# Quantised transformer layers with self-attention, masked cross-attention and a two-group attention

A Trainium2 kernel in raw Bass, and a series of changes to it. Each change is traced through the code, then its result is given.

Two loops over layers and batches run on five engine programs that are ordered only by semaphores. In each attention Tensor computes scores into PSUM banks 0 to 3 and the products with `vhead` into bank 6, and Scalar takes exponentials and copies bank 6 to `oT` in `copy_out`. Tensor then transposes `oT` into bank 7 in `turn_out`, and Vector divides by the row sums in `normalise`. Pool refills the two halves of `vhead` alternately, and some semaphores start with preset increments so that the first uses of a double buffer need not wait. In the second loop an output stage passes pairs of tiles through `fin[j]`, a transpose into `ps`, `finT[j]` and a matmul.

## The inputs

The reference program's inputs, by name, type and shape:

~~~text
x: float32 [2, 1024, 288]
ctx_1152: float32 [2, 154, 288]
mask_BxSxS2_ff0: float32 [2, 1024, 154]
L0_xattn_ln1_g: float32 [288]
L0_xattn_ln1_b: float32 [288]
L0_xattn_wq1: float32 [288, 288]
L0_xattn_bq1: float32 [288]
L0_xattn_wk1: float32 [288, 288]
L0_xattn_bk1: float32 [288]
L0_xattn_wv1: float32 [288, 288]
L0_xattn_bv1: float32 [288]
L0_xattn_wo1: float32 [288, 288]
L0_xattn_bo1: float32 [288]
L0_xattn_ln2_g: float32 [288]
L0_xattn_ln2_b: float32 [288]
L0_xattn_wq2: float32 [288, 288]
L0_xattn_bq2: float32 [288]
L0_xattn_wk2: float32 [288, 288]
L0_xattn_bk2: float32 [288]
L0_xattn_wv2: float32 [288, 288]
L0_xattn_bv2: float32 [288]
L0_xattn_wo2: float32 [288, 288]
L0_xattn_bo2: float32 [288]
L0_xattn_ln3_g: float32 [288]
L0_xattn_ln3_b: float32 [288]
L0_xattn_wfc1: float32 [1152, 288]
L0_xattn_bfc1: float32 [1152]
L0_xattn_wfc2: float32 [288, 1152]
L0_xattn_bfc2: float32 [288]
L1_xattn_ln1_g: float32 [288]
L1_xattn_ln1_b: float32 [288]
L1_xattn_wq1: float32 [288, 288]
L1_xattn_bq1: float32 [288]
L1_xattn_wk1: float32 [288, 288]
L1_xattn_bk1: float32 [288]
L1_xattn_wv1: float32 [288, 288]
L1_xattn_bv1: float32 [288]
L1_xattn_wo1: float32 [288, 288]
L1_xattn_bo1: float32 [288]
L1_xattn_ln2_g: float32 [288]
L1_xattn_ln2_b: float32 [288]
L1_xattn_wq2: float32 [288, 288]
L1_xattn_bq2: float32 [288]
L1_xattn_wk2: float32 [288, 288]
L1_xattn_bk2: float32 [288]
L1_xattn_wv2: float32 [288, 288]
L1_xattn_bv2: float32 [288]
L1_xattn_wo2: float32 [288, 288]
L1_xattn_bo2: float32 [288]
L1_xattn_ln3_g: float32 [288]
L1_xattn_ln3_b: float32 [288]
L1_xattn_wfc1: float32 [1152, 288]
L1_xattn_bfc1: float32 [1152]
L1_xattn_wfc2: float32 [288, 1152]
L1_xattn_bfc2: float32 [288]
L2_xattn_Wq: float32 [288, 288]
L2_xattn_Wk: float32 [288, 288]
L2_xattn_Wv: float32 [288, 288]
L2_xattn_Wo: float32 [288, 288]
L2_xattn_Wk_vip: float32 [288, 288]
L2_xattn_Wv_vip: float32 [288, 288]
L2_xattn_Wo_vip: float32 [288, 288]
L3_xattn_Wq: float32 [288, 288]
L3_xattn_Wk: float32 [288, 288]
L3_xattn_Wv: float32 [288, 288]
L3_xattn_Wo: float32 [288, 288]
L3_xattn_Wk_vip: float32 [288, 288]
L3_xattn_Wv_vip: float32 [288, 288]
L3_xattn_Wo_vip: float32 [288, 288]
~~~

## The kernel

This version passes the check below. Parts that the changes do not touch are left out, as marked.

~~~python
from contextlib import ExitStack
import concourse.bass as bass
from concourse import mybir
F32 = mybir.dt.float32
BF16 = mybir.dt.bfloat16
ALU = mybir.AluOpType
ACT = mybir.ActivationFunctionType
AX = mybir.AxisListType
P = 128
B, S, C = 2, 1024, 288
H, D = 16, 18
FF = 1152
S2 = 154
NVIP = 68
NT = S // P
KC = 96
CT = C // KC
FT = FF // KC
ZR = 9
KZ = KC + ZR
QKV = 3 * C
R1 = (QKV + 3 * C + FF) // KC
R2 = C // KC
O_WO, O_Q2, O_O2, O_F1, O_F2 = QKV, QKV + C, QKV + 2 * C, QKV + 3 * C, QKV + 3 * C + FF
OALL = O_F2 + C
MR = 4
SK = MR + 6 * D
VW = 32
MAGIC = 12582912.0
QSCALE = float(D) ** -0.5
def dims(ap, pattern, **sizes):
    return ap.rearrange(pattern, **sizes)
# ... lines 33 to 52 left out
class Stage:
    def __init__(self, name, sem):
# ... lines 55 to 66 left out
        self.in_ready = sem(f"{name}_in_ready")
        self.inT_ready = sem(f"{name}_inT_ready")
        self.inT_done = sem(f"{name}_inT_done")
def xattn_stack(nc, x, ctxT, mask, maskT, wrows, wfc2, bias, lng, lnb, wkvT, bkv, w23T, out, scratch):
    with ExitStack() as ctx:
        def sb(name, shape, dt=F32):
            return ctx.enter_context(nc.sbuf_tensor(name, shape, dt))
        def sem(name):
            return ctx.enter_context(nc.semaphore(name))
# ... lines 76 to 84 left out
        arena = sb("arena", [P, 2 * H * S // 2])
        qreg, kreg = arena[:, 0:H * S // 2], arena[:, H * S // 2:]
        qstk = dims(qreg.bitcast(BF16), "p (h s) -> p h s", h=H)
        kstk = dims(kreg.bitcast(BF16), "p (h s) -> p h s", h=H)
        values = sb("values", [P, NT, H, D + 1])
        values2 = sb("values2", [P, 2, H, D + 1])
# ... lines 91 to 93 left out
        q8T = dims(work[:, NT * C:NT * C + NT * CT * P // 2].bitcast(BF16), "p (t c n) -> p t c n", t=NT, c=CT)
        attn = sb("attn", [P, NT, C])[:, :, :]
        q8 = sb("q8", [P, NT, C + ZR], BF16)
        prod = sb("prod", [P, 2, QKV])
        stk = sb("stk", [P, 2, 2, H, SK], BF16)
        vhead = sb("vhead", [P, 2, NT, VW])
        oT = sb("oT", [P, 512])
        ident = sb("ident", [P, P], BF16)
        identf = sb("identf", [P, P])
        mx = sb("mx", [P, 2, NT, 2])
        m1 = sb("m1", [P, NT])
        mparts = sb("mparts", [P, 2, NT, MR], BF16)
        rec = sb("rec", [P, 2, NT])
        stats = sb("stats", [P, NT, 6])
        mv = sb("mv", [P, NT, 2])
        vpe = sb("vpe", [P, NT])
        rstd = sb("rstd", [P, NT])
        mhalf = sb("mhalf", [P, NT])
        magic = sb("magic", [P, 1])
        amax = sb("amax", [P, NT])
        sc = sb("sc", [P, NT])
        rs = sb("rs", [P, NT])
        qsum = sb("qsum", [P, NT])
        qres = sb("qres", [P, 2, NT])
        amax2 = sb("amax2", [P, 2])
# ... lines 119 to 122 left out
        RW = R1 + R2
        wstat = sb("wstat", [P, 8, RW])
        swT = sb("swT", [RW, KC])
        wst1 = dims(arena[0:KC, 0:R1 * C], "p (r c) -> p r c", r=R1)
        qw1 = dims(arena[0:KC, R1 * C:R1 * C + R1 * (C + ZR) // 2].bitcast(BF16), "p (r c) -> p r c", r=R1)
        o = R1 * C + R1 * (C + ZR) // 2
        qw2 = arena[0:KC, o:o + (R2 * (FF + ZR) + 1) // 2].bitcast(BF16)[:, 0:R2 * (FF + ZR)]
        qw2 = dims(qw2, "p (r c) -> p r c", r=R2)
        wst2 = dims(work[0:KC, 0:R2 * FF], "p (r c) -> p r c", r=R2)
        kstk2 = dims(kreg[:, 0:H * S2 // 2].bitcast(BF16), "p (h s) -> p h s", h=H)
        o = H * S2 // 2
        MK = S2 // 2
        maskT_sb = dims(kreg[0:MK, o:o + 2 * S], "p (k s) -> p k s", k=2)
        masked = dims(kreg[:, o:o + NT * S2], "p (t s) -> p t s", t=NT)
        o += 2 * S
        maskTp = dims(kreg[0:MK, o:o + 3 * S].bitcast(BF16), "p (k r s) -> p k r s", k=2, r=3)
        o += 3 * S
        mask_sb = dims(kreg[:, o:o + NT * S2], "p (t s) -> p t s", t=NT)
        o += NT * S2
        ctxT_sb = dims(kreg[0:KC, o:o + CT * S2], "p (c s) -> p c s", c=CT)
        attn_vip = dims(kreg[:, H * S2 // 2:H * S2 // 2 + NT * C], "p (t c) -> p t c", t=NT)
        wkv = dims(qreg[0:KC, 0:CT * 2 * C], "p (c o) -> p c o", c=CT)
        bkv_sb = qreg[:, CT * 2 * C:CT * 2 * C + 2 * C]
        ff = [arena[:, j * FF:(j + 1) * FF] for j in range(2)]
        o = 2 * FF
        FQ = (FF + ZR + 1) // 2
        ffq = [arena[:, o + j * FQ:o + (j + 1) * FQ].bitcast(BF16) for j in range(2)]
        o += 2 * FQ
        FP = FT * P // 2
# ... lines 152 to 154 left out
        ps = ctx.enter_context(nc.psum_tensor("ps", [P, 8, 512], F32))
        def bank(n, parts=P):
            return ps[0:parts, n, :]
        def bank_bf(n, parts=P):
            return ps[0:parts, n, :].bitcast(BF16)
        def heads_of(ap, copies):
            return dims(ap, "p (h d) -> p h d", h=H).unsqueeze(2).to_broadcast([ap.shape[0], H, copies, D])
        def stack_q(j, slot, copies):
            v = stk[:, j, 0, :, MR + slot * D:MR + (slot + copies) * D]
            return dims(v, "p h (r d) -> p h r d", r=copies)
        def stack_k(j, slot, copies, parts=P):
            v = stk[0:parts, j, 1, :, MR:SK]
            v = dims(v, "p h (r d) -> p h r d", r=6)
            return v[:, :, slot:slot + 2 * copies - 1:2, :]
        def stack_psum(first, width=P):
            v = dims(ps[0:SK, first:first + 2, :].bitcast(BF16), "p a (h n) -> p (a h) n", h=H // 2)
            return v[:, :, 0:width]
        consts_ready = sem("consts_ready")
        ident_ready = sem("ident_ready")
        x_loaded = sem("x_loaded")
# ... lines 175 to 205 left out
        ctx_begin = sem("ctx_begin")
        ctx_loaded = sem("ctx_loaded")
        x_final = sem("x_final")
        stored = sem("stored")
        kv = {k: {n: sem(f"{k}_{n}") for n in ("kv_begin", "kv_mm", "kv_stk", "kv_tr", "kv_done")}
              for k in ("cross", "vip")}
        st_qkv, st_q2, st_q3 = Stage("qkv", sem), Stage("q2", sem), Stage("q3", sem)
        st_out = Stage("out", sem)
        at_self = Attention("self", sem, [(t * P, P) for t in range(NT)], S, 1, 2)
        at_cross = Attention("cross", sem, [(0, MK), (MK, MK)], S2, 1, 1)
        at_vip = Attention("vip", sem, [(0, S2 - NVIP), (S2 - NVIP, NVIP)], S2, 2, 2)
        block = ctx.enter_context(nc.Block())
        passed = {e.engine.name: sem(f"passed_{e.engine.name}") for e in (nc.tensor, nc.vector, nc.gpsimd)}
        def stand(engine, semaphore, value):
            engine.wait_ge(semaphore, value)
            engine.sem_inc(passed[engine.engine.name], 1)
        @block.sync
        def _(sp):
            for b in range(B):
                sp.dma_start(xs[:, b], x[b].rearrange("(t p) c -> p t c", p=P)).then_inc(x_loaded, 16)
            with sp.Fori(0, 2) as l:
                sp.wait_ge(prep_begin, l + 1)
                sp.dma_start(wst1, wrows[l].rearrange("(r p) c -> p r c", p=KC)).then_inc(prep_loaded, 16)
                sp.dma_start(wst2, wfc2[l].rearrange("(r p) c -> p r c", p=KC)).then_inc(prep_loaded, 16)
                sp.dma_start(bias_row[:, :], bias[bass.ds(l, 1), :].partition_broadcast(P)).then_inc(prep_loaded, 16)
                sp.dma_start(dims(g_row[:, :, :], "p a c -> p (a c)"), lng[bass.ds(l, 1), :].partition_broadcast(P)).then_inc(prep_loaded, 16)
                sp.dma_start(dims(b_row[:, :, :], "p a c -> p (a c)"), lnb[bass.ds(l, 1), :].partition_broadcast(P)).then_inc(prep_loaded, 16)
                sp.wait_ge(swt_ready, l + 1)
                sp.dma_start(scratch[0].rearrange("(r c) -> r c", c=KC), swT[:, :]).then_inc(swt_stored, 16)
                sp.wait_ge(swt_stored, (l + 1) * 16)
                sp.dma_start(sw_row[:, :], scratch[0:1, :].partition_broadcast(P)).then_inc(sw_loaded, 16)
                with sp.Fori(0, B) as b:
                    it = sp.snap(l * B + b)
                    sp.wait_ge(cross_begin, it + 1)
                    sp.dma_start(wkv, wkvT[l].rearrange("(c p) o -> p c o", p=KC)).then_inc(cross_loaded, 16)
                    sp.dma_start(bkv_sb, bkv[bass.ds(l, 1), :].partition_broadcast(P)).then_inc(cross_loaded, 16)
                    sp.dma_start(ctxT_sb, ctxT[b].rearrange("(c p) s -> p c s", p=KC)).then_inc(cross_loaded, 16)
                    sp.dma_start(maskT_sb, maskT[b].rearrange("(k p) s -> p k s", p=MK)).then_inc(cross_loaded, 16)
                    sp.dma_start(mask_sb, mask[b].rearrange("(t p) s -> p t s", p=P)).then_inc(cross_loaded, 16)
            with sp.Fori(0, 2) as l:
                sp.wait_ge(layer_begin, l + 1)
                sp.dma_start(w23[0:KC], w23T[l].rearrange("(c p) o -> p c o", p=KC)).then_inc(w23_loaded, 16)
                with sp.Fori(0, B) as b:
                    it = sp.snap(l * B + b)
                    sp.wait_ge(ctx_begin, it + 1)
                    sp.dma_start(ctxT_sb, ctxT[b].rearrange("(c p) s -> p c s", p=KC)).then_inc(ctx_loaded, 16)
            sp.wait_ge(x_final, 1)
            for b in range(B):
                sp.dma_start(out[b].rearrange("(t p) c -> p t c", p=P), xs[:, b]).then_inc(stored, 16)
            sp.wait_ge(stored, 16 * B)
        @block.gpsimd
        def _(pool):
            pool.memset(ident[:, :], 0.0)
            pool.memset(identf[:, :], 0.0)
            pool.drain()
            for m in (ident, identf):
                pool.affine_select(out=m[:, :], in_=m[:, :], compare_op=ALU.not_equal, fill=1.0,
                                   base=0, pattern=[[-1, P]], channel_multiplier=1).then_inc(ident_ready, 1)
            pool.memset(vhead[:, :, :, :], 0.0)
            pool.memset(mhalf[:, :], -0.5)
            pool.memset(values[:, :, :, D:D + 1], 1.0)
            pool.drain()
            def rstd_of(m):
                pool.wait_ge(var_ready, m + 1)
                pool.tensor_tensor(rstd[:, :], vpe[:, :], mhalf[:, :], ALU.pow).then_inc(rstd_ready, 1)
            def add_bias(b, it, c, i, o0):
                stand(pool, scale_ready, it * 5 + c + 1)
                pool.tensor_tensor(xs[:, b], xs[:, b],
                                   bias_row[:, o0:o0 + C].unsqueeze(1).to_broadcast([P, NT, C]),
                                   ALU.add).then_inc(xb_done, 1)
            def head_values(at, src, it):
                def one(h, j, n, first):
                    stand(pool, at.ot_ready, n + 1 if first else n)
                    pool.tensor_copy(vhead[:, j, 0:src.shape[1], 0:D + 1], src[:, :, h, :]).then_inc(at.vh_ready, 1)
                one(0, 0, it * H, True)
                one(1, 1, it * H + 1, False)
                with pool.Fori(1, H // 2) as u_pair:
                    u = pool.snap(u_pair * 2)
                    for j in range(2):
                        one(u + j, j, pool.snap(it * H + u + j), False)
            with pool.Fori(0, 2) as l:
                with pool.Fori(0, B) as b:
                    it = pool.snap(l * B + b)
                    rstd_of(it * 3)
                    add_bias(b, it, 0, 0, O_WO)
                    with pool.Fori(0, NT // 2) as t_pair:
                        t = pool.snap(t_pair * 2)
                        for j in range(2):
                            g = pool.snap(it * NT + t + j)
                            pool.wait_ge(st_qkv.x_ready, g + 1)
                            pool.tensor_tensor(values[:, t + j, :, 0:D],
                                               dims(prod[:, j, 2 * C:QKV], "p (h d) -> p h d", h=H),
                                               dims(bias_row[:, 2 * C:QKV], "p (h d) -> p h d", h=H),
                                               ALU.add).then_inc(st_qkv.v_done, 1)
                    pool.drain()
                    head_values(at_self, values, it)
                    rstd_of(it * 3 + 1)
                    add_bias(b, it, 2, 1, O_O2)
                    stand(pool, kv["cross"]["kv_done"], it * 2 + 2)
                    head_values(at_cross, values2, it)
                    rstd_of(it * 3 + 2)
                    add_bias(b, it, 4, 2, O_F2)
            with pool.Fori(0, 2) as l:
                with pool.Fori(0, B) as b:
                    it = pool.snap(l * B + b)
                    stand(pool, kv["vip"]["kv_done"], it * 2 + 2)
                    head_values(at_vip, values2, it)
        @block.scalar
        def _(act):
            act.sem_inc(at_self.exp_done, 2)
            act.sem_inc(at_cross.exp_done, 2)
            act.sem_inc(at_vip.exp_done, 2)
            act.sem_inc(st_qkv.tk_free, 1)
            act.sem_inc(ft_free, 1)
            for s in (at_self, at_cross, at_vip):
                act.sem_inc(s.ot_ready, 1)
            act.wait_ge(consts_ready, 1)
            def scale_rows(n, src):
                act.wait_ge(scale_ready, n + 1)
                for t in range(NT):
                    act.activation(hbuf[:, t], src[:, t], ACT.Identity, bias=magic[:, 0:1],
                                   scale=rs[:, t:t + 1]).then_inc(y_ready, 1)
            def split_hi(st, j, g, keys):
                act.wait_ge(st.x_ready, g + 1)
                ins = act.activation(stack_q(j, 0, 3), heads_of(prod[:, j, 0:C], 3), ACT.Copy)
                if keys:
                    ins = act.activation(stack_k(j, 1, 3), heads_of(prod[:, j, C:2 * C], 3), ACT.Copy)
                ins.then_inc(st.hi_ready, 1)
            def split_mid(st, j, g, keys):
                act.wait_ge(st.r_ready, g + 1)
                ins = act.activation(stack_q(j, 3, 2), heads_of(prod[:, j, 0:C], 2), ACT.Copy)
                if keys:
                    ins = act.activation(stack_k(j, 2, 2), heads_of(prod[:, j, C:2 * C], 2), ACT.Copy)
                ins.then_inc(st.mid_ready, 1)
            def attend(at, it):
                KT = at.KT
                def exp(n, j, kt):
                    k0, kn = at.key_tiles[kt]
                    slot = (j * KT + kt) % 4
                    act.wait_ge(at.scores_ready, n * KT + kt + 1)
                    act.wait_ge(at.pv_done, n * KT + kt + 1)
                    act.activation(probs[0:kn, slot, :], dims(ps[0:kn, 2 * (kt % 2):2 * (kt % 2) + 2, :], "p a n -> p (a n)"),
                                   ACT.Exp).then_inc(at.exp_done, 1)
                def copy_rows(h, n):
                    act.wait_ge(at.rows_ready, n + 1)
                    act.activation(qstk[0:at.rows, h, :], bank_bf(7, at.rows), ACT.Copy).then_inc(at.rows_done, 1)
                def copy_out(n):
                    w = 256 * at.groups
                    act.wait_ge(at.pv_done, n * KT + KT + 4)
                    act.activation(oT[:, 0:w], ps[:, 6, 0:w], ACT.Copy).then_inc(at.ot_ready, 1)
                def unit(h, n, j, more, before):
                    exp(n, j, 0)
                    if more:
                        copy_rows(h + 1, n + 1)
                    if before:
                        copy_out(n - 1)
                    for kt in range(1, KT):
                        exp(n, j, kt)
# ... lines 364 to 373 left out
            with act.Fori(0, 2) as l:
# ... lines 375 to 383 left out
                with act.Fori(0, B) as b:
# ... lines 385 to 400 left out
                    with act.Fori(0, NT // 2) as t_pair:
# ... lines 402 to 405 left out
                        for j in range(2):
                            split_mid(st_q2, j, g[j], False)
                    attend(at_cross, it)
                    scale_rows(it * 5 + 3, attn)
                    scale_rows(it * 5 + 4, hbuf)
# ... lines 411 to 425 left out
            with act.Fori(0, 2) as l:
                with act.Fori(0, B) as b:
                    it = act.snap(l * B + b)
                    act.wait_ge(ctx_begin, it + 1)
                    with act.Fori(0, NT // 2) as t_pair:
                        t = act.snap(t_pair * 2)
                        g = [act.snap(it * NT + t + j) for j in range(2)]
                        for j in range(2):
                            act.activation(fin[j][:, 0:C], xs[:, b, t + j], ACT.Copy).then_inc(st_q3.in_ready, 1)
                        for j in range(2):
                            split_hi(st_q3, j, g[j], False)
                        for j in range(2):
                            split_mid(st_q3, j, g[j], False)
                    attend(at_vip, it)
                    act.wait_ge(at_vip.a_done, it * H + H + 2)
                    with act.Fori(0, NT // 2) as t_pair:
                        t = act.snap(t_pair * 2)
                        g = [act.snap(it * NT + t + j) for j in range(2)]
                        for j in range(2):
                            act.wait_ge(st_out.inT_ready, g[j] + 1)
                            act.activation(fin[j][:, 0:C], attn[:, t + j], ACT.Copy)
                            act.activation(fin[j][:, C:2 * C], attn_vip[:, t + j], ACT.Copy)\
                                .then_inc(st_out.in_ready, 1)
        @block.tensor
        def _(pe):
            pe.wait_ge(ident_ready, 2)
            pe.wait_ge(consts_ready, 1)
            def transpose_q8(n):
                pe.wait_ge(q8_ready, n + 1)
                for t in range(NT):
                    if t >= 2:
                        pe.wait_ge(q8t_ready, n * NT + t - 1)
                    for c in range(CT):
                        ins = pe.transpose(bank_bf(t % 2, KZ)[:, c * P:(c + 1) * P],
                                           q8[:, t, c * KC:c * KC + KZ], ident[:, :])
                    ins.then_inc(q8t_psum, 1)
            def linear(t, dst, o0, width):
                for c in range(CT):
                    k = KZ if c == CT - 1 else KC
                    ins = pe.matmul(dst, q8T[0:k, t, c, :], w1T[0:k, c, o0:o0 + width],
                                    start=(c == 0), stop=(c == CT - 1))
                return ins
            def transpose_stack(st, j, g, which, first, ready, free):
                pe.wait_ge(free, g + 1)
                for h in range(H):
                    ins = pe.transpose(stack_psum(first)[:, h], stk[:, j, which, h, :], ident[:, :])
                ins.then_inc(ready, 1)
            def project_out(n, o0, idx):
                with pe.Fori(0, NT // 2) as t_pair:
                    t = pe.snap(t_pair * 2)
                    for j in range(2):
                        g = pe.snap(idx * NT + t + j)
                        pe.wait_ge(q8t_ready, n * NT + NT)
                        pe.wait_ge(lin_free, g + 1)
                        linear(t + j, ps[:, 2 * j, 0:C], o0, C).then_inc(lin_ready, 1)
            def keys_values(kind, it, loaded, need, weights_of):
                s = kv[kind]
                at = at_cross if kind == "cross" else at_vip
                pe.wait_ge(loaded, need)
                pe.wait_ge(s["kv_begin"], it + 1)
# ... lines 486 to 496 left out
            def attend(at, it, kk):
                KT, NP1 = at.KT, at.steps
                per = NP1 // KT
                def pass1(h, n, i):
                    pe.wait_ge(at.pass1_free, n * NP1 + i + 1)
                    if at.key_len == S:
                        t, half = i // 2, i % 2
                        ins = pe.matmul(bank(4 + i % 2), qstk[0:SK, h, t * P:(t + 1) * P],
                                        kk[0:SK, h, half * 512:(half + 1) * 512], start=True, stop=True)
                    else:
                        for k in range(2):
                            t = 2 * i + k
                            ins = pe.matmul(ps[:, 4 + i % 2, 256 * k:256 * k + S2], qstk[0:SK, h, t * P:(t + 1) * P],
                                            kk[0:SK, h, 0:S2], start=True, stop=True)
                    ins.then_inc(at.pass1_ready, 1)
                def rows(n, j):
                    pe.wait_ge(at.parts_ready, n + 1)
                    for t in range(NT):
                        ins = pe.transpose(bank_bf(7, at.rows)[:, t * P:(t + 1) * P],
                                           mparts[:, j, t, 0:at.rows], ident[:, :])
                    ins.then_inc(at.rows_ready, 1)
                def scores(h, n, kt):
                    k0, kn = at.key_tiles[kt]
                    pe.wait_ge(at.exp_done, n * KT + kt + 1)
                    for half in range(2):
                        dst = ps[0:kn, 2 * (kt % 2) + half, :]
                        masked_too = at is at_cross
                        ins = pe.matmul(dst, kk[0:SK, h, k0:k0 + kn], qstk[0:SK, h, half * 512:(half + 1) * 512],
                                        start=True, stop=not masked_too)
                        if masked_too:
                            for r in range(3):
                                ins = pe.matmul(dst, ident[0:kn, 0:kn], maskTp[:, kt, r, half * 512:(half + 1) * 512],
                                                start=False, stop=(r == 2))
                    ins.then_inc(at.scores_ready, 1)
                def products(n, j, kt):
                    k0, kn = at.key_tiles[kt]
                    slot = (j * KT + kt) % 4
                    if kt == 0:
                        pe.wait_ge(at.vh_ready, n + 1)
                        pe.wait_ge(at.ot_ready, n + 1)
                    pe.wait_ge(at.exp_done, n * KT + kt + 3)
                    o0 = 256 * kt if at.groups == 2 else 0
                    first = at.groups == 2 or kt == 0
                    for half in range(2):
                        for q in range(4):
                            ins = pe.matmul(ps[32 * q:32 * q + VW, 6, o0 + half * P:o0 + (half + 1) * P],
                                            vhead[0:kn, j, kt, :], probs[0:kn, slot, half * 512 + q * P:half * 512 + (q + 1) * P],
                                            start=(first and half == 0), stop=(at.groups == 2 or kt == KT - 1),
                                            skip_group_check=True)
                    ins.then_inc(at.pv_done, 1)
                def turn_out(n):
                    pe.wait_ge(at.ot_ready, n + 2)
                    for k in range(2 * at.groups):
                        ins = pe.transpose(ps[:, 7, k * P:(k + 1) * P], oT[:, k * P:(k + 1) * P], identf[:, :])
                    ins.then_inc(at.otr_ready, 1)
                def unit(h, n, j, ahead, more, before):
                    for kt in range(KT):
                        if kt == 0:
                            pe.wait_ge(at.rows_done, n + 1)
                        scores(h, n, kt)
                        if kt == 0 and more:
                            pe.wait_ge(at.a_done, n + 1)
                            rows(n + 1, 1 - j)
                        if ahead:
                            for i in range(kt * per, (kt + 1) * per):
                                pass1(h + 2, n + 2, i)
                        if kt == min(2, KT - 1) and before:
                            if more:
                                pe.wait_ge(at.rows_done, n + 2)
                            else:
                                pe.wait_ge(at.a_done, n + 1)
                            turn_out(n - 1)
# ... lines 569 to 571 left out
                n0 = pe.snap(it * H)
                for i in range(NP1):
                    pass1(0, n0, i)
                for i in range(NP1):
                    pass1(1, n0 + 1, i)
                pe.wait_ge(at.a_done, n0 + 2)
# ... lines 578 to 671 left out
            with pe.Fori(0, 2) as l:
                with pe.Fori(0, B) as b:
# ... lines 674 to 677 left out
                    with pe.Fori(0, NT // 2) as t_pair:
                        t = pe.snap(t_pair * 2)
                        g = [pe.snap(it * NT + t + j) for j in range(2)]
                        for j in range(2):
                            pe.wait_ge(st_q3.in_ready, g[j] + 1)
                            pe.wait_ge(st_q3.acc_free, g[j] + 1)
                            for c in range(CT):
                                ins = pe.transpose(ps[0:KC, j, c * P:(c + 1) * P], fin[j][:, c * KC:(c + 1) * KC], identf[:, :])
                            ins.then_inc(st_q3.inT_ready, 1)
                        for j in range(2):
                            pe.wait_ge(st_q3.inT_done, g[j] + 1)
# ... lines 689 to 696 left out
                    pe.wait_ge(kv["vip"]["kv_done"], it * 2 + 2)
                    attend(at_vip, it, kstk2)
                    with pe.Fori(0, NT // 2) as t_pair:
                        t = pe.snap(t_pair * 2)
                        g = [pe.snap(it * NT + t + j) for j in range(2)]
                        for j in range(2):
                            pe.wait_ge(st_out.in_ready, g[j] + 1)
                            pe.wait_ge(st_out.acc_free, g[j] + 1)
                            for c in range(2 * CT):
                                ins = pe.transpose(ps[0:KC, 2 * j + c // 4, (c % 4) * P:(c % 4 + 1) * P],
                                                   fin[j][:, c * KC:(c + 1) * KC], identf[:, :])
                            ins.then_inc(st_out.inT_ready, 1)
                        for j in range(2):
                            pe.wait_ge(st_out.inT_done, g[j] + 1)
                            for c in range(2 * CT):
                                o0 = C + (c // CT) * C
                                ins = pe.matmul(ps[:, 4 + j, 0:C], finT[j][:, c * P:(c + 1) * P],
                                                w23[0:KC, c % CT, o0:o0 + C], start=(c == 0), stop=(c == 2 * CT - 1))
                            ins.then_inc(st_out.acc_ready, 1)
        @block.vector
        def _(dve):
            for s in (at_self, at_cross, at_vip):
                dve.sem_inc(s.pass1_free, 2)
                dve.sem_inc(s.a_done, 2)
                dve.sem_inc(s.pv_done, 4)
            for s in (st_qkv, st_q2, st_q3):
                dve.sem_inc(s.acc_free, 2)
                dve.sem_inc(s.tq_free, 1)
            dve.sem_inc(st_out.acc_free, 2)
            dve.sem_inc(st_out.inT_ready, 2)
            dve.sem_inc(st_qkv.v_done, 2)
            dve.sem_inc(lin_free, 2)
            dve.sem_inc(f_free, 2)
            dve.sem_inc(wt_free, 2)
            dve.sem_inc(wt2_free, 1)
            dve.memset(magic[:, :], MAGIC)
            dve.memset(stk[:, :, :, :, 0:MR], 0.0)
            dve.memset(values2[:, :, :, :], 1.0)
            dve.drain()
            dve.memset(stk[:, :, 1, :, 0:2], 1.0).then_inc(consts_ready, 1)
            dve.wait_ge(x_loaded, 16 * B)
            def integer_parts(dst, whole, left):
                dve.tensor_copy(dst[:, :, 0:3], whole.unsqueeze(2).to_broadcast([whole.shape[0], whole.shape[1], 3]))
                dve.drain()
                dve.tensor_tensor(left[:, 0], whole, dst[:, :, 0], ALU.subtract)
                dve.drain()
                dve.tensor_copy(dst[:, :, 3:6], left[:, 0].unsqueeze(2).to_broadcast([whole.shape[0], whole.shape[1], 3]))
                dve.drain()
                dve.tensor_tensor(left[:, 1], left[:, 0], dst[:, :, 3], ALU.subtract)
                dve.drain()
                return dve.tensor_copy(dst[:, :, 6:9], left[:, 1].unsqueeze(2).to_broadcast([whole.shape[0], whole.shape[1], 3]))
            def weight_scales(w, a, b):
                st = [wstat[0:KC, k, a:b] for k in range(8)]
                dve.tensor_reduce(st[0], w, AX.X, ALU.max)
                dve.tensor_reduce(st[1], w, AX.X, ALU.min)
                dve.drain()
                dve.tensor_tensor(st[4], st[0], st[1], ALU.subtract)
                dve.drain()
                dve.tensor_scalar(st[2], st[4], 1.0 / 255.0, 1e-8, ALU.mult, ALU.add)
                dve.drain()
                dve.reciprocal(st[3], st[2])
                dve.drain()
                dve.tensor_tensor(st[5], st[1], st[3], ALU.mult)
                dve.drain()
                dve.tensor_scalar(st[6], st[5], -1.0, MAGIC, ALU.mult, ALU.add)
                dve.drain()
                dve.tensor_scalar(st[5], st[6], MAGIC + 128.0, None, ALU.subtract)
                dve.drain()
                return dve.tensor_scalar(st[4], st[5], -1.0, None, ALU.mult)
            def weight_integers(w, qw, a, b, width):
                dve.drain()
                dve.tensor_scalar(qw[:, :, 0:width], w, -128.0, 127.0, ALU.max, ALU.min)
                z, left = wstat[0:KC, 4, a:b], [wstat[0:KC, k, a:b] for k in (6, 7)]
                zdst = dims(qw[:, :, width:width + ZR], "p r (i k) -> p r i k", i=3)
                for k, src in enumerate((z, left[0], left[1])):
                    ins = dve.tensor_copy(zdst[:, :, :, k], src.unsqueeze(2).to_broadcast([KC, b - a, 3]))
                    if k < 2:
                        dve.drain()
                        dve.tensor_tensor(left[k], src, zdst[:, :, 0, k], ALU.subtract)
                        dve.drain()
                ins.then_inc(qw_ready, 1)
            def quantise(n, src, norm=None):
                if norm:
# ... lines 780 to 785 left out
                    dve.drain()
                    dve.tensor_scalar(vpe[:, :], mv[:, :, 1], eps, None, ALU.add).then_inc(var_ready, 1)
                    dve.wait_ge(rstd_ready, m + 1)
                    for t in range(NT):
# ... lines 790 to 811 left out
            def leftover(st, j, g, keys):
                dve.wait_ge(st.hi_ready, g + 1)
                ins = dve.tensor_tensor(dims(prod[:, j, 0:C], "p (h d) -> p h d", h=H), dims(prod[:, j, 0:C], "p (h d) -> p h d", h=H),
                                        stack_q(j, 0, 1)[:, :, 0], ALU.subtract)
                if keys:
                    ins = dve.tensor_tensor(dims(prod[:, j, C:2 * C], "p (h d) -> p h d", h=H), dims(prod[:, j, C:2 * C], "p (h d) -> p h d", h=H),
                                            stack_k(j, 1, 1)[:, :, 0], ALU.subtract)
                ins.then_inc(st.r_ready, 1)
            def low_part(st, j, g, keys):
                dve.wait_ge(st.mid_ready, g + 1)
                ins = dve.tensor_tensor(stack_q(j, 5, 1)[:, :, 0], dims(prod[:, j, 0:C], "p (h d) -> p h d", h=H),
                                        stack_q(j, 3, 1)[:, :, 0], ALU.subtract)
                if keys:
                    ins = dve.tensor_tensor(stack_k(j, 0, 1)[:, :, 0], dims(prod[:, j, C:2 * C], "p (h d) -> p h d", h=H),
                                            stack_k(j, 2, 1)[:, :, 0], ALU.subtract)
                ins.then_inc(st.stk_ready, 1)
            def copy_queries(st, t, j, g):
                dve.wait_ge(st.tq_ready, g + 1)
                dve.tensor_copy(qstk[0:SK, :, bass.ds((t + j) * P, P)], stack_psum(4)).then_inc(st.tq_free, 1)
            def project_out(b, idx, m, o0):
                stand(dve, xb_done, m + 1)
                with dve.Fori(0, NT // 2) as t_pair:
# ... lines 834 to 840 left out
                    for j in range(2):
                        dve.tensor_tensor(xs[:, b, t + j], xs[:, b, t + j], prod[:, j, 0:C], ALU.add)
                    dve.drain()
            def keys_values(kind, it):
                s = kv[kind]
                at = at_cross if kind == "cross" else at_vip
                dve.drain().then_inc(s["kv_begin"], 1)
                for kt, (k0, kn) in enumerate(at.key_tiles):
# ... lines 849 to 853 left out
                    if kind == "cross":
                        dve.tensor_tensor(kx, keys, bkv_sb[0:kn, 0:C], ALU.add)
                        dve.tensor_tensor(values2[0:kn, kt, :, 0:D], vh, dims(bkv_sb[0:kn, C:2 * C], "p (h d) -> p h d", h=H), ALU.add)
                    else:
                        dve.tensor_copy(kx, keys)
                        dve.tensor_copy(values2[0:kn, kt, :, 0:D], vh)
# ... lines 860 to 869 left out
                    dve.wait_ge(s["kv_tr"], it * 2 + kt + 1)
                    dve.tensor_copy(kstk2[0:SK, :, k0:k0 + kn], stack_psum(4 + 2 * kt, kn)).then_inc(s["kv_done"], 1)
            def attend(at, it, outs):
                NP1, KT = at.steps, at.KT
                def pass1(n, j, i):
                    src = ps[:, 4 + i % 2, :]
                    dve.wait_ge(at.pass1_ready, n * NP1 + i + 1)
                    if at is at_self:
                        dve.tensor_reduce(mx[:, j, i // 2, i % 2:i % 2 + 1], src, AX.X, ALU.max).then_inc(at.pass1_free, 1)
                        return
                    two = dims(src, "p (k n) -> p k n", k=2)
                    if at is at_cross:
                        dve.tensor_tensor(masked[:, 2 * i:2 * i + 2, :], two[:, :, 0:S2], mask_sb[:, 2 * i:2 * i + 2, :], ALU.add)\
                            .then_inc(at.pass1_free, 1)
                        if i == NP1 - 1:
                            dve.drain()
                            dve.tensor_reduce(mx[:, j, :, 0], masked, AX.X, ALU.max)
                        return
                    for k, (k0, kn) in enumerate(at.key_tiles):
                        ins = dve.tensor_reduce(mx[:, j, 2 * i:2 * i + 2, k], two[:, :, k0:k0 + kn], AX.X, ALU.max)
                    ins.then_inc(at.pass1_free, 1)
                def parts(j):
                    dve.drain()
                    if at is at_self:
                        dve.tensor_tensor(m1[:, :], mx[:, j, :, 0], mx[:, j, :, 1], ALU.max)
                        dve.drain()
                        srcs = [m1[:, :]]
                    else:
                        srcs = [mx[:, j, :, k] for k in range(at.groups)]
                    for k, src in enumerate(srcs):
                        dve.tensor_scalar(mparts[:, j, :, 2 * k], src, -1.0, None, ALU.mult)
# ... lines 901 to 905 left out
                def normalise(h, n):
                    dve.wait_ge(at.otr_ready, n + 1)
                    o = [dims(ps[:, 7, k * 256:(k + 1) * 256], "p (t w) -> p t w", w=VW) for k in range(at.groups)]
                    for k in range(at.groups):
                        dve.reciprocal(rec[:, k], o[k][:, :, D])
                    dve.drain()
                    for k in range(at.groups):
                        dst = outs[k][:, :, bass.ds(h * D, D)]
                        ins = dve.tensor_tensor(dst, o[k][:, :, 0:D], rec[:, k].unsqueeze(2).to_broadcast([P, NT, D]), ALU.mult)
                    ins.then_inc(at.a_done, 1)
                def unit(h, n, j, ahead, before):
                    cut = NP1 // 2 if KT > 2 else NP1
                    if ahead:
                        for i in range(cut):
                            pass1(n + 2, j, i)
                    if before:
                        normalise(h - 1, n - 1)
                    if ahead:
                        for i in range(cut, NP1):
                            pass1(n + 2, j, i)
                        parts(j)
# ... lines 927 to 941 left out
            with dve.Fori(0, 2) as l:
# ... lines 943 to 975 left out
                with dve.Fori(0, B) as b:
# ... lines 977 to 1036 left out
                    with dve.Fori(0, NT // 2) as t_pair:
# ... lines 1038 to 1046 left out
                        for j in range(2):
                            dve.tensor_tensor(ff[j], ff[j], bias_row[:, O_F1:O_F2], ALU.add).then_inc(f_in, 1)
                        for j in range(2):
                            dve.wait_ge(f_out, g[j] + 1)
# ... lines 1051 to 1066 left out
                        for j in range(2):
                            dve.tensor_tensor(xs[:, b, t + j], xs[:, b, t + j], prod[:, j, 0:C], ALU.add)
                        dve.drain()
                    dve.drain()
# ... lines 1071 to 1073 left out
            with dve.Fori(0, 2) as l:
                dve.drain().then_inc(layer_begin, 1)
                with dve.Fori(0, B) as b:
# ... lines 1077 to 1079 left out
                    with dve.Fori(0, NT // 2) as t_pair:
                        t = dve.snap(t_pair * 2)
                        g = [dve.snap(it * NT + t + j) for j in range(2)]
                        for j in range(2):
                            dve.wait_ge(st_q3.inT_ready, g[j] + 1)
                            dve.tensor_copy(finT[j][:, 0:CT * P], ps[0:KC, j, 0:CT * P]).then_inc(st_q3.inT_done, 1)
                        for j in range(2):
# ... lines 1087 to 1090 left out
                            dve.engine_nop().then_inc(st_q3.x_ready, 1)
                        for j in range(2):
                            leftover(st_q3, j, g[j], False)
                        for j in range(2):
                            low_part(st_q3, j, g[j], False)
                        for j in range(2):
                            copy_queries(st_q3, t, j, g[j])
                    attend(at_vip, it, [attn, attn_vip])
                    with dve.Fori(0, NT // 2) as t_pair:
                        t = dve.snap(t_pair * 2)
                        g = [dve.snap(it * NT + t + j) for j in range(2)]
                        for j in range(2):
                            dve.wait_ge(st_out.inT_ready, g[j] + 3)
                            dve.tensor_copy(finT[j][:, 0:512], ps[0:KC, 2 * j, :])
                            dve.tensor_copy(finT[j][:, 512:768], ps[0:KC, 2 * j + 1, 0:256]).then_inc(st_out.inT_done, 1)
                        for j in range(2):
                            dve.wait_ge(st_out.acc_ready, g[j] + 1)
                            dve.tensor_tensor(xs[:, b, t + j], xs[:, b, t + j], ps[:, 4 + j, 0:C], ALU.add).then_inc(st_out.acc_free, 1)
            dve.drain().then_inc(x_final, 1)
_INS = ["x", "ctxT", "mask", "maskT", "wrows", "wfc2", "bias", "lng", "lnb", "wkvT", "bkv", "w23T"]
def kernel(**inputs):
    import numpy as np
    import concourse.bacc as bacc
    from concourse.bass_utils import run_bass_kernel_spmd
    a = {k: np.asarray(v) for k, v in inputs.items()}
    def both(names):
        return np.stack([np.concatenate([a[f"L{n}_xattn_{w}"] for w in names], axis=0) for n in (0, 1)])
    def across(layers, names):
        return np.stack([np.concatenate([a[f"L{n}_xattn_{w}"].T for w in names], axis=1) for n in layers])
# ... lines 1120 to 1135 left out
    for name in _INS:
        v = np.ascontiguousarray(arrays[name])
        named[f"in_{name}_dram"] = v
        args.append(nc.dram_tensor(f"in_{name}_dram", v.shape, mybir.dt.from_np(v.dtype), kind="ExternalInput").ap())
    out = nc.dram_tensor("out_dram", (B, S, C), F32, kind="ExternalOutput").ap()
    scratch = nc.dram_tensor("weight_scales_dram", (1, OALL), F32, kind="Internal").ap()
# ... lines 1142 to 1145 left out
~~~

## The check

Each version is built for the chip and then run in the instruction-level simulator with its race detector on. The run must end, and the outputs must be finite and agree with the reference within bounds. A version can fail by a data race (a PSUM bank conflict among them), a semaphore race, a deadlock, NaN or inf, wrong values, a read of memory that it has not written, or a refusal by the build. The simulator fills memory that was never written with NaN and refuses most reads of bytes that still belong to an earlier tile.

## Change 1, to the kernel above

~~~diff
--- before.py
+++ after.py
@@ -275,7 +275,7 @@
                                    ALU.add).then_inc(xb_done, 1)
             def head_values(at, src, it):
                 def one(h, j, n, first):
-                    stand(pool, at.ot_ready, n + 1 if first else n)
+                    stand(pool, at.ot_ready, n if first else n - 1)
                     pool.tensor_copy(vhead[:, j, 0:src.shape[1], 0:D + 1], src[:, :, h, :]).then_inc(at.vh_ready, 1)
                 one(0, 0, it * H, True)
                 one(1, 1, it * H + 1, False)
@@ -317,8 +317,6 @@
             act.sem_inc(at_vip.exp_done, 2)
             act.sem_inc(st_qkv.tk_free, 1)
             act.sem_inc(ft_free, 1)
-            for s in (at_self, at_cross, at_vip):
-                act.sem_inc(s.ot_ready, 1)
             act.wait_ge(consts_ready, 1)
             def scale_rows(n, src):
                 act.wait_ge(scale_ready, n + 1)
@@ -442,7 +440,7 @@
                         t = act.snap(t_pair * 2)
                         g = [act.snap(it * NT + t + j) for j in range(2)]
                         for j in range(2):
-                            act.wait_ge(st_out.inT_ready, g[j] + 1)
+                            act.wait_ge(st_out.inT_ready, g[j])
                             act.activation(fin[j][:, 0:C], attn[:, t + j], ACT.Copy)
                             act.activation(fin[j][:, C:2 * C], attn_vip[:, t + j], ACT.Copy)\
                                 .then_inc(st_out.in_ready, 1)
@@ -533,7 +531,7 @@
                     slot = (j * KT + kt) % 4
                     if kt == 0:
                         pe.wait_ge(at.vh_ready, n + 1)
-                        pe.wait_ge(at.ot_ready, n + 1)
+                        pe.wait_ge(at.ot_ready, n)
                     pe.wait_ge(at.exp_done, n * KT + kt + 3)
                     o0 = 256 * kt if at.groups == 2 else 0
                     first = at.groups == 2 or kt == 0
@@ -545,7 +543,7 @@
                                             skip_group_check=True)
                     ins.then_inc(at.pv_done, 1)
                 def turn_out(n):
-                    pe.wait_ge(at.ot_ready, n + 2)
+                    pe.wait_ge(at.ot_ready, n + 1)
                     for k in range(2 * at.groups):
                         ins = pe.transpose(ps[:, 7, k * P:(k + 1) * P], oT[:, k * P:(k + 1) * P], identf[:, :])
                     ins.then_inc(at.otr_ready, 1)
@@ -723,7 +721,6 @@
                 dve.sem_inc(s.acc_free, 2)
                 dve.sem_inc(s.tq_free, 1)
             dve.sem_inc(st_out.acc_free, 2)
-            dve.sem_inc(st_out.inT_ready, 2)
             dve.sem_inc(st_qkv.v_done, 2)
             dve.sem_inc(lin_free, 2)
             dve.sem_inc(f_free, 2)
@@ -1100,7 +1097,7 @@
                         t = dve.snap(t_pair * 2)
                         g = [dve.snap(it * NT + t + j) for j in range(2)]
                         for j in range(2):
-                            dve.wait_ge(st_out.inT_ready, g[j] + 3)
+                            dve.wait_ge(st_out.inT_ready, g[j] + 1)
                             dve.tensor_copy(finT[j][:, 0:512], ps[0:KC, 2 * j, :])
                             dve.tensor_copy(finT[j][:, 512:768], ps[0:KC, 2 * j + 1, 0:256]).then_inc(st_out.inT_done, 1)
                         for j in range(2):
~~~

The change removes the initial increments of `ot_ready` and `st_out.inT_ready` and lowers the waits on both semaphores to compensate. Two things are to be checked: whether every lowered `ot_ready` wait still names the same `copy_out` as before, and whether the Scalar wait `st_out.inT_ready >= g[j]` can always be met and leaves `fin[j]` unwritten until its earlier transposes are done.

`copy_out(n)` now leaves `ot_ready` at `n + 1`, where it left `n + 2`. `products` asks for `n` instead of `n + 1`: copies 0 to `n - 1` both times. `turn_out(n)` asks for `n + 1` instead of `n + 2`: copies through `n`. In `one`, the first head asks for `n`, copies through `n - 1`, and the others for `n - 1`, copies through `n - 2`, the last unit that used the same half of `vhead`. Each wait falls by the one that the start lost, so each names the same copy.

Tensor adds one to `st_out.inT_ready` per tile. Vector's `g[j] + 1` therefore means tile `g[j]` itself. Scalar's `g[j]` means tiles through `g[j] - 1`, one more than before, and `fin[j]` last held tile `g[j] - 2`, so that tile has been read.

The stricter wait can be met. Tensor transposes the `j = 0` tile on its own `in_ready` and on `acc_free`, which concerns the previous pair, before it asks for the `j = 1` tile. No circle forms.

Verdict: it passes the check.

Result: the version passed the check.

## Change 2, on top of change 1

~~~diff
--- before.py
+++ after.py
@@ -103,6 +103,7 @@
         mx = sb("mx", [P, 2, NT, 2])
         m1 = sb("m1", [P, NT])
         mparts = sb("mparts", [P, 2, NT, MR], BF16)
+        masked = sb("masked", [P, 2, S2])
         rec = sb("rec", [P, 2, NT])
         stats = sb("stats", [P, NT, 6])
         mv = sb("mv", [P, NT, 2])
@@ -133,7 +134,6 @@
         o = H * S2 // 2
         MK = S2 // 2
         maskT_sb = dims(kreg[0:MK, o:o + 2 * S], "p (k s) -> p k s", k=2)
-        masked = dims(kreg[:, o:o + NT * S2], "p (t s) -> p t s", t=NT)
         o += 2 * S
         maskTp = dims(kreg[0:MK, o:o + 3 * S].bitcast(BF16), "p (k r s) -> p k r s", k=2, r=3)
         o += 3 * S
@@ -275,7 +275,7 @@
                                    ALU.add).then_inc(xb_done, 1)
             def head_values(at, src, it):
                 def one(h, j, n, first):
-                    stand(pool, at.ot_ready, n if first else n - 1)
+                    stand(pool, at.ot_ready, n + 1 if first else n)
                     pool.tensor_copy(vhead[:, j, 0:src.shape[1], 0:D + 1], src[:, :, h, :]).then_inc(at.vh_ready, 1)
                 one(0, 0, it * H, True)
                 one(1, 1, it * H + 1, False)
@@ -317,6 +317,8 @@
             act.sem_inc(at_vip.exp_done, 2)
             act.sem_inc(st_qkv.tk_free, 1)
             act.sem_inc(ft_free, 1)
+            for s in (at_self, at_cross, at_vip):
+                act.sem_inc(s.ot_ready, 1)
             act.wait_ge(consts_ready, 1)
             def scale_rows(n, src):
                 act.wait_ge(scale_ready, n + 1)
@@ -721,6 +723,7 @@
                 dve.sem_inc(s.acc_free, 2)
                 dve.sem_inc(s.tq_free, 1)
             dve.sem_inc(st_out.acc_free, 2)
+            dve.sem_inc(st_out.inT_ready, 2)
             dve.sem_inc(st_qkv.v_done, 2)
             dve.sem_inc(lin_free, 2)
             dve.sem_inc(f_free, 2)
@@ -876,11 +879,10 @@
                         return
                     two = dims(src, "p (k n) -> p k n", k=2)
                     if at is at_cross:
-                        dve.tensor_tensor(masked[:, 2 * i:2 * i + 2, :], two[:, :, 0:S2], mask_sb[:, 2 * i:2 * i + 2, :], ALU.add)\
+                        dve.tensor_tensor(masked[:, :, :], two[:, :, 0:S2], mask_sb[:, 2 * i:2 * i + 2, :], ALU.add)\
                             .then_inc(at.pass1_free, 1)
-                        if i == NP1 - 1:
-                            dve.drain()
-                            dve.tensor_reduce(mx[:, j, :, 0], masked, AX.X, ALU.max)
+                        dve.drain()
+                        dve.tensor_reduce(mx[:, j, 2 * i:2 * i + 2, 0], masked[:, :, :], AX.X, ALU.max)
                         return
                     for k, (k0, kn) in enumerate(at.key_tiles):
                         ins = dve.tensor_reduce(mx[:, j, 2 * i:2 * i + 2, k], two[:, :, k0:k0 + kn], AX.X, ALU.max)
~~~

The change gives `masked` its own two-tile buffer reduced at every step, restores the initial increments of `ot_ready` and `st_out.inT_ready`, and raises the `head_values` waits by one. Two things are to be checked: whether each `masked` pair is fully reduced into `mx` before the next step overwrites it, and whether the unedited waits on both semaphores match the restored starting counts.

At each cross step `tensor_tensor` fills `masked`, `dve.drain()` follows, and `tensor_reduce` writes two columns of `mx`. Between that reduce and the next step's `tensor_tensor` stands only a wait on Tensor's `pass1_ready`, so nothing but issue order on Vector's queue separates them. This gap lies in cross attention, which every iteration reaches after self-attention.

`head_values` was raised to suit the preset, but `products` still asks `ot_ready` for `n`, which now means copies through `n - 2`. For unit 1, key tile 0, that is 1, the preset. Its `vh_ready` wait for 2 is met by Pool's copy for unit 1, which asks `ot_ready` for the preset alone. Its `exp_done` wait for `KT + 3` is the preset 2, unit 0's `KT` exponentials and unit 1's first. On Scalar, `unit` issues that `exp`, then `copy_rows`, and only then `copy_out(n - 1)`, which reads bank 6. Tensor may therefore write bank 6 while `copy_out(0)` reads it, in the same quadrants.

`turn_out` is short by one as well, but in unit 1 it also stands behind `rows_done`, raised after that `exp`. Of the `inT_ready` waits, in the second layer loop, Vector's is short by two and Scalar's by one.

Verdict: it fails with a data race.

Result: the version failed with a data race.

~~~text
PsumBankConflict: PSUM bank conflict (core 0): PE WRITE(ps) and the earlier Activation READ(ps) both use PSUM bank 6, partitions 0-31, and nothing orders them: the earlier instruction is Activation instruction #94 and engine PE is only synchronized with Activation instructions through #92. Two engines may not access one 2048-byte PSUM bank within the same 32-partition quadrant at the same time, reads included and whether or not their bytes overlap (here partitions 0-127 on Activation and 0-31 on PE): the bank is one single-ported RAM per partition and the hardware does not arbitrate. On trn2 the NEFF runs to completion and NRT reports TRAINIUM_NC_ERROR_TYPE_PSUM_COLLISION (NRT_EXEC_COMPLETED_WITH_ERR, code 1004), a colliding read can return corrupted data and a colliding Activation or DVE write is mostly dropped; measured for every pairing of a PE write, an Activation read or write and a DVE read or write in one block, clean across quadrants and across banks. Order the two with a semaphore wait, or put them on different banks. (neuron-cc's scheduler fences such pairs, in a pass concourse does not run; Tile serializes the accesses to each PSUM bank.)
[cut]
~~~

## Change 3, to the kernel above

~~~diff
--- before.py
+++ after.py
@@ -442,7 +442,7 @@
                         t = act.snap(t_pair * 2)
                         g = [act.snap(it * NT + t + j) for j in range(2)]
                         for j in range(2):
-                            act.wait_ge(st_out.inT_ready, g[j] + 1)
+                            act.wait_ge(st_out.inT_ready, g[j])
                             act.activation(fin[j][:, 0:C], attn[:, t + j], ACT.Copy)
                             act.activation(fin[j][:, C:2 * C], attn_vip[:, t + j], ACT.Copy)\
                                 .then_inc(st_out.in_ready, 1)
~~~

The change lowers by one the Scalar engine's wait on `st_out.inT_ready` before it refills `fin[j]` in the output stage. Two things are to be checked: whether `g[j]`, counted with the two initial increments, implies that the transposes of the tile last held in `fin[j]` have finished, and whether some other wait on the Scalar engine orders that refill after those transposes.

`st_out.inT_ready` starts at 2 by `dve.sem_inc(st_out.inT_ready, 2)`, and Tensor adds one after the last transpose of each tile. A wait for `g[j]` is thus met with `g[j] - 2` tiles transposed, tiles 0 to `g[j] - 3`. There are two buffers, so `fin[j]` last held tile `g[j] - 2`, one beyond what the wait covers. For tile 2 the wait is for 2, which holds before any transpose has run.

On Scalar, `act.wait_ge(at_vip.a_done, it * H + H + 2)` stands before the loop and is passed before tile 0 is even copied, so it says nothing about tile 0's transposes. Inside the loop the `inT_ready` wait is the only one.

The order of events is then open. Scalar fills `fin[0]` with tile 0 and `fin[1]` with tile 1, passes the wait for 2, and writes tile 2 of `attn` into `fin[0]`. Tensor's six transposes of tile 0 may still be reading it, so they can take columns of tile 2.

Verdict: it fails with a data race.

Result: the version failed with a data race.

~~~text
RaceCondition: Single-core race (core 0)
WRITE(work) without proper synchronization with prior op READ(work) which is PE instruction #14827, but this WRITE is only synchronized with PE instructions through #14826.
Prior Instruction I-5475 :  PE Matmult wait:S[out_acc_free]>=R[PE_tmp_5471] out=[dt.float32@ps_set:[[4096, 96], [1, 128]]] in=[dt.float32@identf_set:[[128, 128], [1, 128]], dt.float32@work_set:[[4096, 128], [1, 96]]] start_tensor_calc=True stop_tensor_calc=True is_transpose=True tile_size=(128, 128) tile_position=(0, 0) 
Current Instruction I-1457 : ACT Activation out=[dt.float32@work_set:[[4096, 128], [1, 288]]] in=[dt.float32@attn_set:R[Activation_tmp_1455][[2304, 128], [1, 288]], 0, 1, 0] func=ActivationFunctionType.Copy 
~~~

## Change 4, to the kernel above

~~~diff
--- before.py
+++ after.py
@@ -545,7 +545,7 @@
                                             skip_group_check=True)
                     ins.then_inc(at.pv_done, 1)
                 def turn_out(n):
-                    pe.wait_ge(at.ot_ready, n + 2)
+                    pe.wait_ge(at.ot_ready, n + 1)
                     for k in range(2 * at.groups):
                         ins = pe.transpose(ps[:, 7, k * P:(k + 1) * P], oT[:, k * P:(k + 1) * P], identf[:, :])
                     ins.then_inc(at.otr_ready, 1)
~~~

The change lowers by one the wait on `ot_ready` in `turn_out`, while the initial increment and the other waits stay. Two things are to be checked: whether `n + 1`, counted with the initial increment, implies that `copy_out(n)` has written `oT`, and whether an earlier Tensor-engine wait, such as the one in `products`, establishes that before `turn_out` on every path, the last unit included.

`ot_ready` starts at 1 and `copy_out` adds one per unit, so it reads `n + 1` after `copy_out(n - 1)` and `n + 2` only after `copy_out(n)`. The lowered wait in `turn_out(n)` is met while `oT` still holds unit `n - 1`.

`products` of unit `n + 1` waits for `n + 2`, which does name `copy_out(n)`; where it precedes `turn_out(n)` on Tensor it makes up the loss. The last unit has no such successor. `unit` turns only `n - 1`, yet `normalise` needs `otr_ready` at `n + 1` for every unit, so the last `turn_out` stands outside `unit`. The next `products` belongs to the next call of `attend`.

Take unit 15 of the first self-attention. `turn_out(15)` asks for 16: the preset and copies 0 to 14. `copy_out(15)` waits on `pv_done` for unit 15's final products, and no printed Tensor wait between them and `turn_out(15)` names that copy. The transposes read `oT` with nothing ordering them against the write by `copy_out(15)`, so they can take unit 14's rows.

Verdict: it fails with a data race.

Result: the version failed with a data race.

~~~text
RaceCondition: Single-core race (core 0)
WRITE(oT) without proper synchronization with prior op READ(oT) which is PE instruction #2150, but this WRITE is only synchronized with PE instructions through #2149.
Prior Instruction I-3321 :  PE Matmult wait:S[self_ot_ready]>=R[PE_tmp_3064] out=[dt.float32@ps_set+3584:[[4096, 128], [1, 128]]] in=[dt.float32@identf_set:[[128, 128], [1, 128]], dt.float32@oT_set:[[512, 128], [1, 128]]] start_tensor_calc=True stop_tensor_calc=True is_transpose=True tile_size=(128, 128) tile_position=(0, 0) 
Current Instruction I-959 : ACT Activation wait:S[self_pv_done]>=R[Activation_tmp_956] out=[dt.float32@oT_set:[[512, 128], [1, 256]]] in=[dt.float32@ps_set+3072:[[4096, 128], [1, 256]], 0, 1, 0] func=ActivationFunctionType.Copy  update:S[self_ot_ready]++1
~~~
